# A change to a kernel

A Trainium2 kernel in Tile for eight cores. Each change is traced through the code before it is run; then its result is given, and at the end why.

## The inputs

From the reference program:

~~~python
kernel_name = 'mk_seq_preln_d1_jaxref_r4_77cb8c'
_drawn_inputs = setup_float32
def setup_float32(seed: int=0):
    np.random.seed(seed)
    _w = jnp.asarray
    def _L0_attn_setup():
        import jax, jax.numpy as jnp
        import numpy as np
        BLOCK = 64
        EPS = 1e-06
        def _silu(x):
            return x * jax.nn.sigmoid(x)
        key = jax.random.key(0)
        k1, k2, k3, k4 = jax.random.split(key, 4)
        embed_dim, hidden_dim = (512, 512)
        b, n, h = (2, 1024, 16)
        x = jax.random.normal(k1, (b, n, embed_dim), dtype=jnp.float32)
        slope_rate = jax.random.uniform(k2, (h, 1, 1), dtype=jnp.float32, minval=0.01, maxval=1.0)
        W_qkvu = jax.random.normal(k3, (4 * hidden_dim, embed_dim), dtype=jnp.float32) / np.sqrt(embed_dim)
        W_out = jax.random.normal(k4, (embed_dim, hidden_dim), dtype=jnp.float32) / np.sqrt(hidden_dim)
        return {'x': x, 'slope_rate': slope_rate, 'W_qkvu': W_qkvu, 'W_out': W_out}
    _L0_attn_in = _L0_attn_setup()
    def _L0_ffn_setup():
        import jax, jax.numpy as jnp
        import numpy as np
        HIDDEN = 512
        INTER = 1408
        B, S = (2, 512)
        def _ternary(key, shape):
            return jax.random.randint(key, shape, -1, 2).astype(jnp.float32)
        key = jax.random.key(0)
        ks = jax.random.split(key, 7)
        x = jax.random.normal(ks[0], (B, S, HIDDEN), dtype=jnp.float32)
        gate_w = _ternary(ks[1], (INTER, HIDDEN))
        up_w = _ternary(ks[2], (INTER, HIDDEN))
        down_w = _ternary(ks[3], (HIDDEN, INTER))
        gate_s = jax.random.uniform(ks[4], (INTER,), minval=0.01, maxval=0.1, dtype=jnp.float32)
        up_s = jax.random.uniform(ks[5], (INTER,), minval=0.01, maxval=0.1, dtype=jnp.float32)
        down_s = jax.random.uniform(ks[6], (HIDDEN,), minval=0.01, maxval=0.1, dtype=jnp.float32)
        return {'x': x, 'gate_w': gate_w, 'up_w': up_w, 'down_w': down_w, 'gate_s': gate_s, 'up_s': up_s, 'down_s': down_s}
    _L0_ffn_in = _L0_ffn_setup()
    _d = {'L0_attn_x': _L0_attn_in['x'], 'L0_attn_slope_rate': _L0_attn_in['slope_rate'], 'L0_attn_W_qkvu': _L0_attn_in['W_qkvu'], 'L0_attn_W_out': _L0_attn_in['W_out'], 'L0_ffn_gate_w': _L0_ffn_in['gate_w'], 'L0_ffn_up_w': _L0_ffn_in['up_w'], 'L0_ffn_down_w': _L0_ffn_in['down_w'], 'L0_ffn_gate_s': _L0_ffn_in['gate_s'], 'L0_ffn_up_s': _L0_ffn_in['up_s'], 'L0_ffn_down_s': _L0_ffn_in['down_s']}
    _x0 = _d['L0_attn_x']
    _d['L0_attn_x'] = jax.random.normal(jax.random.fold_in(jax.random.key(0), 1), (4, 1024, 512), dtype=_x0.dtype)
    del _x0
    return _d
def setup_float32(seed=0):
    import zlib
    import numpy as np
    out = dict(_drawn_inputs(seed))
    spreads = {}
    factors = {}
    for name, (base, spread) in spreads.items():
        noise = np.random.default_rng([zlib.crc32(name.encode()), seed]).standard_normal(out[name].shape)
        drawn = base * np.exp(spread * noise) if base else spread * noise
        out[name] = jnp.asarray(drawn.astype(out[name].dtype))
    for name, factor in factors.items():
        out[name] = (out[name] * factor).astype(out[name].dtype)
    return out
def setup_inputs():
    return {k: jnp.asarray(v).astype(jnp.bfloat16) for k, v in setup_float32(0).items()}
~~~

## The kernel

This version passes the check below.

~~~python
from contextlib import ExitStack
from concourse import bass, mybir
from concourse.libnrt import PhysicalAddress, logical_to_physical_core_id
from concourse.replica_groups import get_dma_mask_from_physical
BF = mybir.dt.bfloat16
F32 = mybir.dt.float32
ALU = mybir.AluOpType
ACT = mybir.ActivationFunctionType
POOL = mybir.EngineType.Pool
SP = mybir.EngineType.SP
ALL8 = ("core_a", "core_b", "hbm")
ARMS = 256
ENGINES = {mybir.EngineType.PE, mybir.EngineType.Activation, mybir.EngineType.DVE, POOL, SP}
def input_shard_spec():
    return {
        "L0_attn_x": (("core_a", "core_b"), "hbm", None),
        "L0_attn_W_out": (ALL8, None),
        "L0_ffn_gate_w": (None, ("core_b", "hbm")),
        "L0_ffn_up_w": (None, ("core_b", "hbm")),
        "L0_ffn_down_w": (ALL8, None),
        "L0_ffn_down_s": (ALL8,),
    }
def peer_of(arm, rank):
    logical = arm.logical - arm.logical % 8 + rank
    phys = logical_to_physical_core_id(logical, arm.node_id_4)
    return PhysicalAddress.from_phys(phys, arm.node_id_4)
def kernel(tc, ins, outs):
    nc = tc.nc
    out = outs[0]
    x_in = ins["L0_attn_x"]
    slope = ins["L0_attn_slope_rate"]
    wqkvu = ins["L0_attn_W_qkvu"]
    wout = ins["L0_attn_W_out"]
    gw, uw, dw = ins["L0_ffn_gate_w"], ins["L0_ffn_up_w"], ins["L0_ffn_down_w"]
    gs, us, ds_ = ins["L0_ffn_gate_s"], ins["L0_ffn_up_s"], ins["L0_ffn_down_s"]
    with ExitStack() as es:
        cp = es.enter_context(tc.sbuf_pool(name="const", bufs=1))
        wp = es.enter_context(tc.sbuf_pool(name="work", bufs=4))
        pool = es.enter_context(tc.psum_pool(name="ps", bufs=1))
        pp, sp, st = [0, 1, 2], [3, 4, 5, 6], [7]
        def ct(shape, dt, name, tag=None):
            return cp.tile(shape, dt, name=name, tag=tag or name)
        def ps(dt=F32, ring=pp):
            b = ring.pop(0)
            ring.append(b)
            return pool.tile([128, 512 if dt == F32 else 1024], dt, name="ps", tag=f"b{b}")
        ev1 = ct([128, 8, 512], BF, "ev1")
        ev2 = ct([128, 8, 1664], BF, "ev2")
        ev3 = ct([128, 8, 704], BF, "ev3")
        mine1 = ct([128, 512], BF, "mine1")
        mine2 = ct([128, 1664], BF, "mine2")
        mine3 = ct([128, 704], BF, "mine3")
        sin = ct([128, 128], BF, "sin")
        pieces = [(0, 0, 512), (1, 0, 512), (2, 0, 512), (3, 0, 256), (3, 256, 256)]
        gath = [ct([128, 8, n], BF, f"gath{i}") for i, (_, _, n) in enumerate(pieces)]
        nc.gpsimd.memset(sin[:], 0.0)
        cc = es.enter_context(
            tc.collective(
                replica_groups=[list(range(8))],
                shared_outs=[ev1[:], ev2[:], ev3[:], sin[:]] + [g[:] for g in gath],
                sems=4 + len(pieces),
            )
        )
        s_w1, s_w2, s_w3, s_st, *s_g = cc.sems
        es.enter_context(tc.manual_schedule(engines=ENGINES))
        groups = "R p f -> S p R f"
        wz = ct([128, 512], BF, "wz")
        nc.vector.memset(wz[:], 0.0)
        pw = ps(ring=st)
        def warm_pe(n):
            for _ in range(n):
                nc.tensor.matmul(pw[:], lhsT=wz[:, 0:128], rhs=wz[:], start=True, stop=True)
        warm_pe(9)
        nhalf = ct([128, 1], F32, "nhalf")
        nc.vector.memset(nhalf[:], -0.5)
        ones = ct([128, 1], BF, "ones")
        nc.vector.memset(ones[:], 1.0)
        warm = ct([128, 1], F32, "warm")
        nc.scalar.activation(warm[:], nhalf[:], ACT.Exp)
        xs = ct([128, 4, 512], BF, "xs")
        xv = x_in[0].rearrange("(t p) f -> p t f", p=128)
        wk_n = ct([128, 4, 512], BF, "wk_n")
        wq_n = ct([128, 4, 512], BF, "wq_n")
        qview = wqkvu[0:512, :].rearrange("(m p) f -> p m f", p=128)
        kview = wqkvu[512:1024, :].rearrange("(m p) f -> p m f", p=128)
        slh = ct([16, 1], BF, "slh")
        slb = ct([128, 16], BF, "slb")
        fd = ct([16, 256], BF, "fd")
        mask = ct([128, 16, 128], BF, "mask")
        dtab = ct([128, 4, 130], BF, "dtab")
        nc.sync.dma_start(slh[:], slope[:, :, 0])
        nc.sync.dma_start(xs[:, 0, :], xv[:, 0, :])
        nc.sync.dma_start(
            slb[:], slope[:, :, :].rearrange("h a b -> (h a b)").partition_broadcast(128)
        )
        nc.sync.dma_start(xs[:, 1, :], xv[:, 1, :])
        nc.sync.dma_start(wk_n[:, 0:2, :], kview[:, 0:2, :])
        nc.sync.dma_start(xs[:, 2:4, :], xv[:, 2:4, :])
        nc.sync.dma_start(wk_n[:, 2:4, :], kview[:, 2:4, :])
        dist = ct([16, 129], F32, "dist")
        nc.gpsimd.iota(dist[:], pattern=[[-1, 129]], base=128, channel_multiplier=0,
                       allow_small_or_imprecise_dtypes=True)
        nc.gpsimd.memset(fd[:, 129:256], 0.0)
        nslh = ct([16, 1], F32, "nslh")
        nc.vector.tensor_scalar_mul(nslh[:], slh[:], -1.0)
        nc.scalar.activation(fd[:, 0:129], dist[:], ACT.Exp, scale=nslh[:])
        fdd = tc.dram_tile([16, 256], BF, name="fdd")
        vu = ct([128, 512], BF, "vu")
        gu_n = ct([128, 11, 128], BF, "gu_n")
        wo_n = ct([64, 512], BF, "wo_n")
        dw_n = ct([64, 1408], BF, "dw_n")
        gus = ct([22, 128], BF, "gus")
        dsc = ct([64, 1], BF, "dsc")
        def load_mask(g0, g1):
            src = fdd[:]
            nc.sync.dma_start(
                mask[:, 4 * g0 : 4 * g1, :],
                bass.AP(src.tensor, src.offset + 4 * g0 * 256 + 1,
                        [[1, 128], [256, 4 * (g1 - g0)], [1, 128]]))
        for arm in tc.SwitchCoreId([SP], n=ARMS):
            r = arm.logical % 8
            nc.sync.dma_start(vu[:], wqkvu[1024 + r * 128 : 1152 + r * 128, :])
        nc.sync.dma_start(fdd[:], fd[:])
        nc.sync.dma_start(wq_n[:], qview)
        load_mask(0, 1)
        src = fdd[:]
        for j in range(4):
            nc.sync.dma_start(
                dtab[32 * j : 32 * j + 32, :, :],
                bass.AP(src.tensor, src.offset + j * 256, [[0, 32], [1024, 4], [1, 130]]))
        for arm in tc.SwitchCoreId([SP], n=ARMS):
            r = arm.logical % 8
            nc.sync.dma_start(gu_n[:], (gw if r < 4 else uw)[:, :].rearrange("(j p) f -> p j f", p=128))
        load_mask(1, 2)
        nc.sync.dma_start(wo_n[:], wout[:, :])
        load_mask(2, 4)
        nc.sync.dma_start(dsc[:], ds_[:].unsqueeze(1))
        nc.sync.dma_start(dw_n[:], dw[:, :])
        nc.sync.dma_start(gus[0:11, :], gs[:].rearrange("(j p) -> j p", p=128))
        nc.sync.dma_start(gus[11:22, :], us[:].rearrange("(j p) -> j p", p=128))
        ident = ct([128, 128], BF, "ident")
        nc.gpsimd.memset(ident[:], 0.0)
        nc.gpsimd.affine_select(
            out=ident[:], in_=ident[:], compare_op=ALU.not_equal, fill=1.0,
            base=0, pattern=[[-1, 128]], channel_multiplier=1,
        )
        lamh = ct([128, 16], F32, "lamh")
        lam = ct([128, 4, 4], F32, "lam")
        nc.scalar.activation(lamh[:], slb[:], ACT.Exp, scale=-128.0)
        def chunk_decay():
            nc.gpsimd.memset(lam[:, 0, :], 1.0)
            for j in range(4):
                sl_ = slice(32 * j, 32 * j + 32)
                nc.gpsimd.tensor_copy(
                    lam[sl_, 1, :], lamh[:].rearrange("p (g j) -> p j g", j=4)[sl_, j, :])
            for c in (2, 3):
                nc.gpsimd.tensor_tensor(lam[:, c, :], lam[:, c - 1, :], lam[:, 1, :], ALU.mult)
        warm2 = ct([128, 1], F32, "warm2")
        nc.scalar.activation(warm2[:], nhalf[:], ACT.Silu)
        def evac(eng, dst, src):
            if eng == "v":
                nc.vector.tensor_copy(dst, src)
            else:
                nc.scalar.copy(dst, src)
        def transpose4(src, dst, eng, pool=None):
            p = ps(BF, pool or pp)
            for k in range(4):
                nc.tensor.transpose(
                    p[:, k * 128 : k * 128 + 128], src[:, k * 128 : k * 128 + 128], ident[:]
                )
            evac(eng, dst, p[:, 0:512].rearrange("p (k f) -> p k f", k=4))
        def ln_stats(src):
            bn = wp.tile([128, 1, 6], F32, name="bn", tag="bn")
            nc.vector.bn_stats(bn[:, 0, :], src)
            return ln_final(bn)
        def ln_final(bn):
            mv = wp.tile([128, 2], F32, name="mv", tag="mv")
            rs = wp.tile([128, 1], F32, name="rs", tag="rs")
            nc.vector.bn_aggr(mv[:], bn[:])
            nc.gpsimd.tensor_scalar_add(rs[:], mv[:, 1:2], 1e-5)
            nc.gpsimd.tensor_tensor(rs[:], rs[:], nhalf[:], ALU.pow)
            return mv, rs
        def ln_apply(src, mv, rs):
            xn = wp.tile([128, 512], BF, name="xn", tag="xn")
            nc.vector.tensor_scalar(xn[:], src, mv[:, 0:1], rs[:], ALU.subtract, ALU.mult)
            return xn
        xTh = [ct([128, 4, 256], BF, f"xT{h}") for h in range(2)]
        def xT(k, t0, t1):
            return xTh[t0 // 2][:, k, (t0 % 2) * 128 : (t0 % 2 + t1 - t0) * 128]
        def xT_dst(t):
            return xTh[t // 2][:, :, (t % 2) * 128 : (t % 2 + 1) * 128]
        wkT = ct([128, 4, 512], BF, "wkT")
        wqT = ct([128, 4, 512], BF, "wqT")
        msl = [slice(m * 128, m * 128 + 128) for m in range(4)]
        s1 = [None] * 4
        s1[0] = ln_stats(xs[:, 0, :])
        s1[1] = ln_stats(xs[:, 1, :])
        xn0 = ln_apply(xs[:, 0, :], *s1[0])
        s1[2] = ln_stats(xs[:, 2, :])
        xn1 = ln_apply(xs[:, 1, :], *s1[1])
        s1[3] = ln_stats(xs[:, 3, :])
        xn2 = ln_apply(xs[:, 2, :], *s1[2])
        transpose4(wk_n[:, 0, :], wkT[:, :, msl[0]], "s", sp)
        warm_pe(2)
        transpose4(xn0, xT_dst(0), "s")
        transpose4(wk_n[:, 1, :], wkT[:, :, msl[1]], "s", sp)
        m1 = mine1[:].rearrange("p (k f) -> p k f", k=4)
        transpose4(vu, m1, "s")
        inc1 = cc.remote_dma_broadcast_einops(ev1[:], mine1[:], remote_sem=s_w1, repeat=groups)
        cc.wait_inc(s_w1, inc1, acquire=[ev1[:]])
        transpose4(xn1, xT_dst(1), "v")
        transpose4(wk_n[:, 2, :], wkT[:, :, msl[2]], "s", sp)
        transpose4(wk_n[:, 3, :], wkT[:, :, msl[3]], "s", sp)
        transpose4(wq_n[:, 0, :], wqT[:, :, msl[0]], "s", sp)
        xn3 = ln_apply(xs[:, 3, :], *s1[3])
        transpose4(xn2, xT_dst(2), "v")
        kT = ct([128, 4, 512], BF, "kT")
        qT = ct([128, 4, 512], BF, "qT")
        qd = ct([128, 4, 512], BF, "qd")
        uT = [ct([128, 4, 256], BF, f"uT{h}") for h in range(2)]
        vN = ct([128, 4, 512], BF, "vN")
        kd = ct([128, 4, 512], BF, "kd")
        def proj_mm(p, w, g, t0, t1):
            for k in range(4):
                nc.tensor.matmul(p[:, t0 * 128 : t1 * 128], lhsT=w[:, k, msl[g]],
                                 rhs=xT(k, t0, t1), start=k == 0, stop=k == 3)
        def proj(w, dst, g):
            p = ps()
            proj_mm(p, w, g, 0, 2)
            proj_mm(p, w, g, 2, 4)
            nc.scalar.activation(dst[:, g, :], p[:], ACT.Silu)
        def qdecay(g, eng=nc.gpsimd):
            eng.tensor_tensor(
                qd[:, g, :].rearrange("p (c m) -> p c m", c=4),
                qT[:, g, :].rearrange("p (c m) -> p c m", c=4),
                dtab[:, g, 127::-1].unsqueeze(1).to_broadcast([128, 4, 128]), ALU.mult)
        gusT = ct([128, 22], F32, "gusT")
        dsf = ct([64, 1], F32, "dsf")
        dd = ct([64, 64], BF, "dd")
        def share_out():
            p = ps(ring=st)
            for k in range(4):
                nc.tensor.matmul(p[:, k * 64 : k * 64 + 64], lhsT=wo_n[:, msl[k]],
                                 rhs=ident[0:64, 0:64], start=True, stop=True)
            nc.scalar.copy(mine2[:, 1408:1664], p[:, 0:256])
        def share2():
            for j0, j1 in ((0, 6), (6, 11)):
                p = ps(BF)
                for j in range(j0, j1):
                    nc.tensor.transpose(p[:, (j - j0) * 128 : (j - j0) * 128 + 128],
                                        gu_n[:, j, :], ident[:])
                nc.scalar.copy(mine2[:, j0 * 128 : j1 * 128], p[:, 0 : (j1 - j0) * 128])
            inc2 = cc.remote_dma_broadcast_einops(ev2[:], mine2[:], remote_sem=s_w2, repeat=groups)
            cc.wait_inc(s_w2, inc2, acquire=[ev2[:]])
        def ffn_scales():
            p = ps(BF)
            nc.tensor.transpose(p[:, 0:22], gus[:], ident[0:22, 0:22])
            nc.scalar.copy(gusT[:], p[:, 0:22])
        def share3():
            for j0, j1 in ((0, 8), (8, 11)):
                p = ps()
                for j in range(j0, j1):
                    nc.tensor.matmul(p[:, (j - j0) * 64 : (j - j0) * 64 + 64],
                                     lhsT=dw_n[:, j * 128 : j * 128 + 128],
                                     rhs=dd[:], start=True, stop=True)
                nc.scalar.copy(mine3[:, j0 * 64 : j1 * 64], p[:, 0 : (j1 - j0) * 64])
        def send3():
            inc3 = cc.remote_dma_broadcast_einops(ev3[:], mine3[:], remote_sem=s_w3, repeat=groups)
            cc.wait_inc(s_w3, inc3, acquire=[ev3[:]])
        P = [None] * 16
        def scores(g):
            banks = [ps(ring=sp) for _ in range(4)]
            for c in range(4):
                for j in range(4):
                    sl_ = slice(32 * j, 32 * j + 32)
                    nc.tensor.matmul(banks[j][:, msl[c]], lhsT=kT[sl_, g, msl[c]],
                                     rhs=qT[sl_, g, msl[c]], start=True, stop=True)
            for j in range(4):
                pt = cp.tile([128, 4, 128], BF, name="P", tag=f"P{4 * g + j}")
                src = banks[j][:].rearrange("p (c m) -> p c m", c=4)
                if j == 3:
                    raw = wp.tile([128, 4, 128], BF, name="raw", tag="raw", bufs=4)
                    nc.scalar.copy(raw[:], src)
                    src = raw[:]
                nc.vector.tensor_tensor(
                    pt[:], src, mask[:, 4 * g + j, ::-1].unsqueeze(1).to_broadcast([128, 4, 128]),
                    ALU.mult)
                P[4 * g + j] = pt
        def vproj(t):
            p = ps()
            for k in range(4):
                nc.tensor.matmul(p[:], lhsT=xT(k, t, t + 1), rhs=ev1[:, 0:4, msl[k]],
                                 start=k == 0, stop=k == 3)
            nc.scalar.copy(vN[:, t, :], p[:])
        kdT = ct([128, 4, 512], BF, "kdT")
        def kdecay(g):
            nc.gpsimd.tensor_tensor(
                kdT[:, g, :].rearrange("p (c m) -> p c m", c=4),
                kT[:, g, :].rearrange("p (c m) -> p c m", c=4),
                dtab[:, g, 1:129].unsqueeze(1).to_broadcast([128, 4, 128]), ALU.mult)
        def ktrans(t):
            p = ps(BF)
            for g in range(4):
                nc.tensor.transpose(p[:, msl[g]], kdT[:, g, msl[t]], ident[:])
            nc.scalar.copy(kd[:, t, :], p[:, 0:512])
        pk0, pq0, pk1 = ps(), ps(), ps()
        proj_mm(pk0, wkT, 0, 0, 2)
        proj_mm(pk1, wkT, 1, 0, 2)
        transpose4(xn3, xT_dst(3), "v", sp)
        proj_mm(pq0, wqT, 0, 0, 2)
        proj_mm(pk0, wkT, 0, 2, 4)
        nc.scalar.activation(kT[:, 0, :], pk0[:], ACT.Silu)
        proj_mm(pq0, wqT, 0, 2, 4)
        nc.scalar.activation(qT[:, 0, :], pq0[:], ACT.Silu)
        proj_mm(pk1, wkT, 1, 2, 4)
        nc.scalar.activation(kT[:, 1, :], pk1[:], ACT.Silu)
        del pk0, pq0, pk1
        def wtrans(w_n, w_t, m):
            transpose4(w_n[:, m, :], w_t[:, :, msl[m]], "v", pp)
        L = ct([128, 4, 128], F32, "L")
        fs = ct([128, 128], BF, "fs")
        tmp = ct([128, 128], F32, "tmp")
        def b3(a):
            return a.rearrange("p (g e) -> p g e", g=4)
        pa = None
        def states(c):
            for g in range(4):
                for j in range(4):
                    h = 4 * g + j
                    nc.tensor.matmul(
                        pa[32 * j : 32 * j + 32, c * 128 + g * 32 : c * 128 + g * 32 + 32],
                        lhsT=kd[:, c, h * 32 : h * 32 + 32], rhs=vN[:, c, h * 32 : h * 32 + 32],
                        start=True, stop=True)
        lam1 = lam[:, 1, :].unsqueeze(2).to_broadcast([128, 4, 32])
        def chain_mul(c):
            nc.vector.tensor_tensor(b3(tmp[:]), b3(L[:, c, :]), lam1, ALU.mult)
        def chain(c):
            if c == 0:
                nc.vector.tensor_copy(L[:, 1, :], pa[:, msl[0]])
            else:
                dst = L[:, c + 1, :] if c < 3 else fs[:]
                nc.vector.tensor_tensor(dst, tmp[:], pa[:, msl[c]], ALU.add)
            if c < 3:
                chain_mul(c + 1)
        def uproj(half, g):
            p = ps()
            for k in range(4):
                nc.tensor.matmul(p[:, 0:256], lhsT=ev1[:, 4 + g, msl[k]], rhs=xTh[half][:, k, :],
                                 start=k == 0, stop=k == 3)
            nc.scalar.mul(uT[half][:, g, :], p[:, 0:256], 512.0 ** 0.5)
        wtrans(wq_n, wqT, 1)
        kdecay(0)
        kdecay(1)
        scores(0)
        proj(wkT, kT, 2)
        kdecay(2)
        proj(wkT, kT, 3)
        kdecay(3)
        proj(wqT, qT, 1)
        wtrans(wq_n, wqT, 2)
        wtrans(wq_n, wqT, 3)
        share_out()
        scores(1)
        share2()
        pa = ps(ring=st)
        chunk_decay()
        proj(wqT, qT, 2)
        qdecay(0)
        qdecay(1)
        vproj(0)
        ktrans(0)
        ktrans(1)
        scores(2)
        qdecay(2)
        vproj(1)
        states(0)
        chain(0)
        ktrans(2)
        ktrans(3)
        vproj(2)
        states(1)
        chain(1)
        nc.gpsimd.tensor_copy(dsf[:], dsc[:])
        nc.gpsimd.tensor_scalar_mul(dd[:], ident[0:64, 0:64], dsf[:, 0:1])
        vproj(3)
        states(2)
        chain(2)
        proj(wqT, qT, 3)
        states(3)
        chain(3)
        for arm in tc.SwitchCoreId([POOL], n=ARMS):
            r = arm.logical % 8
            if r % 2 == 0:
                to = peer_of(arm, r + 1)
                cc.remote_dma(sin[:], fs[:], remote_sem=s_st, pid=to.pnc, routing_id=to.rid,
                              dma_engine_mask=get_dma_mask_from_physical(arm.pa.phys, to.phys))
            else:
                cc.wait_inc(s_st, 16, acquire=[sin[:]])
        qdecay(3, nc.vector)
        uproj(0, 0)
        scores(3)
        for g in range(1, 4):
            uproj(0, g)
        uproj(1, 0)
        S = ct([128, 4, 128], F32, "S")
        Sb = ct([128, 4, 128], BF, "Sb")
        def scaled_state():
          nc.vector.tensor_tensor(
            S[:, 1:4, :].rearrange("p c (g e) -> p c g e", g=4),
            b3(sin[:]).unsqueeze(1).to_broadcast([128, 3, 4, 32]),
            lam[:, 1:4, :].unsqueeze(3).to_broadcast([128, 3, 4, 32]), ALU.mult)
        def total_state():
          nc.vector.tensor_tensor(Sb[:, 1:4, :], S[:, 1:4, :], L[:, 1:4, :], ALU.add)
        def part(t, c0, n):
            return t[:].rearrange("p a b -> p (a b)")[:, c0 * 512 : c0 * 512 + n * 4].rearrange(
                "p (a b) -> p a b", a=4)
        uo = [part(wk_n, c, 128) for c in range(4)]
        osq = [part(wq_n, c, 128) for c in range(4)]
        x1 = ct([128, 4, 512], F32, "x1")
        x2T = [part(wkT, t, 128) for t in range(4)]
        p0a, p0b = ps(ring=sp), ps(ring=st)
        po = [None] + [ps(ring=sp) for _ in range(3)]
        def po_at(c, g):
            if c:
                return po[c][:, msl[g]]
            return (p0a if g < 2 else p0b)[:, msl[g % 2]]
        def av(c):
            for g in range(4):
                for j in range(4):
                    h = 4 * g + j
                    nc.tensor.matmul(po_at(c, g)[32 * j : 32 * j + 32],
                                     lhsT=vN[:, c, h * 32 : h * 32 + 32], rhs=P[h][:, c, :],
                                     start=g == 0 or (c == 0 and g == 2), stop=False)
        def inter(c):
            for g in range(4):
                for j in range(4):
                    sl_ = slice(32 * j, 32 * j + 32)
                    nc.tensor.matmul(po_at(c, g)[sl_],
                                     lhsT=(Sb[:, c, :] if c else sin[:])[sl_, g * 32 : g * 32 + 32], rhs=qd[sl_, g, msl[c]],
                                     start=False, stop=g == 3 or (c == 0 and g == 1),
                                     tile_position=(32 * j, 32 * j))
        def halves(c):
            if c:
                return [(slice(0, 4), po[c][:].rearrange("p (g m) -> p g m", g=4))]
            return [(slice(0, 2), p0a[:, 0:256].rearrange("p (g m) -> p g m", g=2)),
                    (slice(2, 4), p0b[:, 0:256].rearrange("p (g m) -> p g m", g=2))]
        def square(c, h=0):
            gs_, pv = halves(c)[h]
            nc.scalar.activation(osq[c][:, gs_, :], pv, ACT.Square)
        def gated(c, h=0):
            gs_, pv = halves(c)[h]
            nc.vector.tensor_tensor(uo[c][:, gs_, :], pv, uT[c // 2][:, gs_, msl[c % 2]], ALU.mult)
        rmss = [None] * 4
        def rms(t):
            pr = ps()
            for g in range(4):
                nc.tensor.matmul(pr[:, 0:1], lhsT=osq[t][:, g, :], rhs=ones[:],
                                 start=g == 0, stop=g == 3)
            r = wp.tile([128, 1], F32, name="rms", tag="rms")
            nc.vector.tensor_scalar_add(r[:], pr[:, 0:1], 512e-6)
            nc.gpsimd.tensor_tensor(r[:], r[:], nhalf[:], ALU.pow)
            rmss[t] = r
        lnd = [None] * 4
        def outproj(t, c0=0, n=512, pool=None):
            p = ps(ring=pool or pp)
            for g in range(4):
                a = 1408 + g * 64
                nc.tensor.matmul(p[:, 0:n], lhsT=uo[t][:, g, :],
                                 rhs=ev2[:, c0 // 64 : (c0 + n) // 64, a : a + 64],
                                 start=g == 0, stop=g == 3)
            return p
        def resid(t, p, c0=0, n=512):
            nc.vector.scalar_tensor_tensor(x1[:, t, c0 : c0 + n], p[:, 0:n], rmss[t][:],
                                           xs[:, t, c0 : c0 + n], ALU.mult, ALU.add)
        def stats2(t):
            lnd[t] = ln_stats(x1[:, t, :])
        def ln2(t):
            lnd[t] = ln_apply(x1[:, t, :], *lnd[t])
        def ln2_act(t):
            mv, rs = lnd[t]
            xn = wp.tile([128, 512], BF, name="xn", tag="xn")
            nb = wp.tile([128, 1], F32, name="nb", tag="nb")
            nc.gpsimd.tensor_tensor(nb[:], mv[:, 0:1], rs[:], ALU.mult)
            nc.gpsimd.tensor_scalar_mul(nb[:], nb[:], -1.0)
            nc.scalar.activation(xn[:], x1[:, t, :], ACT.Identity, bias=nb[:], scale=rs[:])
            lnd[t] = xn
        def trans2(t):
            transpose4(lnd[t], x2T[t], "s")
        av(0)
        av(1)
        scaled_state()
        inter(0)
        gated(0, 0)
        square(0, 1)
        gated(0, 1)
        square(0, 0)
        total_state()
        uproj(1, 1)
        ffn_scales()
        rms(0)
        q0a = outproj(0, 0, 256)
        q0b = outproj(0, 256, 256)
        inter(1)
        square(1)
        bn0 = wp.tile([128, 2, 6], F32, name="bn0", tag="bn0")
        resid(0, q0a, 0, 256)
        nc.vector.bn_stats(bn0[:, 0, :], x1[:, 0, 0:256])
        resid(0, q0b, 256, 256)
        nc.vector.bn_stats(bn0[:, 1, :], x1[:, 0, 256:512])
        lnd[0] = ln_final(bn0)
        gated(1)
        uproj(1, 2)
        uproj(1, 3)
        share3()
        send3()
        ln2(0)
        rms(1)
        av(2)
        inter(2)
        square(2)
        p1a = outproj(1, 0, 256)
        trans2(0)
        p1b = outproj(1, 256, 256)
        gated(2)
        sp.insert(3, 7)
        hd = [ct([128, 11, 128], BF, f"hd{t}") for t in range(4)]
        def gate_up(t, j):
            p = ps(ring=sp)
            for w in range(2):
                for k in range(4):
                    nc.tensor.matmul(p[:, msl[w]],
                                     lhsT=ev2[:, 4 * w + k, j * 128 : j * 128 + 128],
                                     rhs=x2T[t][:, k, :], start=k == 0, stop=k == 3)
            sg = wp.tile([128, 128], BF, name="sg", tag="sg")
            nc.scalar.activation(sg[:], p[:, 0:128], ACT.Silu, scale=gusT[:, j : j + 1])
            nc.vector.scalar_tensor_tensor(hd[t][:, j, :], p[:, 128:256], gusT[:, 11 + j : 12 + j],
                                           sg[:], ALU.mult, ALU.mult)
        pend = {}
        ov = out[:, :, :].rearrange("b (h t p) f -> p t (b h) f", h=2, t=4)
        def down(i):
            t, c0, n = pieces[i]
            p = ps()
            for j in range(11):
                nc.tensor.matmul(p[:, 0:n], lhsT=hd[t][:, j, :],
                                 rhs=ev3[:, c0 // 64 : (c0 + n) // 64, j * 64 : j * 64 + 64],
                                 start=j == 0, stop=j == 10)
                if t < 3 and j == 4:
                    trans2(t + 1)
            y = wp.tile([128, n], BF, name="y", tag=f"y{i}", bufs=1)
            nc.vector.tensor_tensor(y[:], p[:, 0:n], x1[:, t, c0 : c0 + n], ALU.add)
            for arm in tc.SwitchCoreId([POOL, SP], n=ARMS):
                r = arm.logical % 8
                to = peer_of(arm, 0)
                if r != 0:
                    cc.remote_dma(gath[i][:, r, :], y[:], remote_sem=s_g[i], pid=to.pnc,
                                  routing_id=to.rid,
                                  dma_engine_mask=get_dma_mask_from_physical(arm.pa.phys, to.phys))
                else:
                    n_in = 0
                    for q in range(1, 8):
                        n_in += bin(get_dma_mask_from_physical(
                            peer_of(arm, q).phys, arm.pa.phys)).count("1")
                    cc.wait_inc(s_g[i], n_in, acquire=[gath[i][:]])
                    nc.sync.dma_start(ov[:, t, 0, c0 : c0 + n], y[:])
                    nc.sync.dma_start(ov[:, t, 1:8, c0 : c0 + n], gath[i][:, 1:8, :])
        for t in range(4):
            for j in range(11):
                gate_up(t, j)
                n = t + 1
                if t == 0 and j == 0:
                    av(3)
                    inter(3)
                    square(3)
                    gated(3)
                elif 0 < t < 3 and j == 0:
                    rms(n)
                elif 0 < t < 3 and j == 1:
                    pend[n] = outproj(n)
                elif t < 3 and j == (3 if t else 2):
                    if t == 0:
                        resid(1, p1a, 0, 256)
                        resid(1, p1b, 256, 256)
                    else:
                        resid(n, pend.pop(n))
                elif t < 3 and j == (5 if t else 3):
                    stats2(n)
                elif t < 3 and j == 9:
                    ln2_act(n)
            down(t)
        down(4)
~~~

## The check

Each version is built for the chip and then run in the instruction-level simulator with its race detector on. The run must end, and the outputs must be finite and agree with the reference within bounds. A version can fail by a data race, a semaphore race, a deadlock, NaN or inf, wrong values, a read of memory that it has not written, or a refusal by the build. The simulator fills memory that was never written with NaN and refuses most reads of bytes that still belong to an earlier tile. Tile gives a tile its slot at its first write; tiles of one tag take their slots in the order in which the code first writes them, while other ready work may be reordered; a deadlock over slots is found when the kernel is built.

## Change 1, to the kernel above

~~~diff
--- before.py
+++ after.py
@@ -44,10 +44,10 @@
             b = ring.pop(0)
             ring.append(b)
             return pool.tile([128, 512 if dt == F32 else 1024], dt, name="ps", tag=f"b{b}")
-        ev1 = ct([128, 8, 512], BF, "ev1")
+        ev1 = ct([128, 8, 704], BF, "ev1")
         ev2 = ct([128, 8, 1664], BF, "ev2")
         ev3 = ct([128, 8, 704], BF, "ev3")
-        mine1 = ct([128, 512], BF, "mine1")
+        mine1 = ct([128, 704], BF, "mine1")
         mine2 = ct([128, 1664], BF, "mine2")
         mine3 = ct([128, 704], BF, "mine3")
         sin = ct([128, 128], BF, "sin")
@@ -81,22 +81,29 @@
         xv = x_in[0].rearrange("(t p) f -> p t f", p=128)
         wk_n = ct([128, 4, 512], BF, "wk_n")
         wq_n = ct([128, 4, 512], BF, "wq_n")
-        qview = wqkvu[0:512, :].rearrange("(m p) f -> p m f", p=128)
         kview = wqkvu[512:1024, :].rearrange("(m p) f -> p m f", p=128)
         slh = ct([16, 1], BF, "slh")
         slb = ct([128, 16], BF, "slb")
         fd = ct([16, 256], BF, "fd")
         mask = ct([128, 16, 128], BF, "mask")
         dtab = ct([128, 4, 130], BF, "dtab")
+        nc.sync.dma_start(xs[:, 0, :], xv[:, 0, :])
         nc.sync.dma_start(slh[:], slope[:, :, 0])
-        nc.sync.dma_start(xs[:, 0, :], xv[:, 0, :])
+        nc.sync.dma_start(xs[:, 1, :], xv[:, 1, :])
+        nc.sync.dma_start(wk_n[:, 0:2, :], kview[:, 0:2, :])
+        nc.sync.dma_start(xs[:, 2:4, :], xv[:, 2:4, :])
+        vu = ct([128, 512], BF, "vu")
+        wqs = ct([48, 512], BF, "wqs")
+        for arm in tc.SwitchCoreId([SP], n=ARMS):
+            r = arm.logical % 8
+            nc.sync.dma_start(vu[:], wqkvu[1024 + r * 128 : 1152 + r * 128, :])
+            nc.sync.dma_start(
+                wqs[:], wqkvu[128:512, :].rearrange("(g r i) f -> g r i f", g=3, r=8)[:, r, :, :])
+        nc.sync.dma_start(wk_n[:, 2:4, :], kview[:, 2:4, :])
+        nc.sync.dma_start(wq_n[:, 0, :], wqkvu[0:128, :])
         nc.sync.dma_start(
             slb[:], slope[:, :, :].rearrange("h a b -> (h a b)").partition_broadcast(128)
         )
-        nc.sync.dma_start(xs[:, 1, :], xv[:, 1, :])
-        nc.sync.dma_start(wk_n[:, 0:2, :], kview[:, 0:2, :])
-        nc.sync.dma_start(xs[:, 2:4, :], xv[:, 2:4, :])
-        nc.sync.dma_start(wk_n[:, 2:4, :], kview[:, 2:4, :])
         dist = ct([16, 129], F32, "dist")
         nc.gpsimd.iota(dist[:], pattern=[[-1, 129]], base=128, channel_multiplier=0,
                        allow_small_or_imprecise_dtypes=True)
@@ -105,7 +112,6 @@
         nc.vector.tensor_scalar_mul(nslh[:], slh[:], -1.0)
         nc.scalar.activation(fd[:, 0:129], dist[:], ACT.Exp, scale=nslh[:])
         fdd = tc.dram_tile([16, 256], BF, name="fdd")
-        vu = ct([128, 512], BF, "vu")
         gu_n = ct([128, 11, 128], BF, "gu_n")
         wo_n = ct([64, 512], BF, "wo_n")
         dw_n = ct([64, 1408], BF, "dw_n")
@@ -117,11 +123,7 @@
                 mask[:, 4 * g0 : 4 * g1, :],
                 bass.AP(src.tensor, src.offset + 4 * g0 * 256 + 1,
                         [[1, 128], [256, 4 * (g1 - g0)], [1, 128]]))
-        for arm in tc.SwitchCoreId([SP], n=ARMS):
-            r = arm.logical % 8
-            nc.sync.dma_start(vu[:], wqkvu[1024 + r * 128 : 1152 + r * 128, :])
         nc.sync.dma_start(fdd[:], fd[:])
-        nc.sync.dma_start(wq_n[:], qview)
         load_mask(0, 1)
         src = fdd[:]
         for j in range(4):
@@ -190,7 +192,7 @@
         def xT_dst(t):
             return xTh[t // 2][:, :, (t % 2) * 128 : (t % 2 + 1) * 128]
         wkT = ct([128, 4, 512], BF, "wkT")
-        wqT = ct([128, 4, 512], BF, "wqT")
+        wqT = [ct([128, 4, 128], BF, f"wqT{g}") for g in range(4)]
         msl = [slice(m * 128, m * 128 + 128) for m in range(4)]
         s1 = [None] * 4
         s1[0] = ln_stats(xs[:, 0, :])
@@ -204,14 +206,17 @@
         warm_pe(2)
         transpose4(xn0, xT_dst(0), "s")
         transpose4(wk_n[:, 1, :], wkT[:, :, msl[1]], "s", sp)
-        m1 = mine1[:].rearrange("p (k f) -> p k f", k=4)
-        transpose4(vu, m1, "s")
+        p = ps(BF)
+        for k in range(4):
+            nc.tensor.transpose(p[:, msl[k]], vu[:, msl[k]], ident[:])
+        for k in range(4):
+            nc.tensor.transpose(p[:, 512 + k * 48 : 560 + k * 48], wqs[:, msl[k]], ident[0:48, 0:48])
+        nc.scalar.copy(mine1[:], p[:, 0:704])
         inc1 = cc.remote_dma_broadcast_einops(ev1[:], mine1[:], remote_sem=s_w1, repeat=groups)
         cc.wait_inc(s_w1, inc1, acquire=[ev1[:]])
         transpose4(xn1, xT_dst(1), "v")
         transpose4(wk_n[:, 2, :], wkT[:, :, msl[2]], "s", sp)
         transpose4(wk_n[:, 3, :], wkT[:, :, msl[3]], "s", sp)
-        transpose4(wq_n[:, 0, :], wqT[:, :, msl[0]], "s", sp)
         xn3 = ln_apply(xs[:, 3, :], *s1[3])
         transpose4(xn2, xT_dst(2), "v")
         kT = ct([128, 4, 512], BF, "kT")
@@ -220,9 +225,17 @@
         uT = [ct([128, 4, 256], BF, f"uT{h}") for h in range(2)]
         vN = ct([128, 4, 512], BF, "vN")
         kd = ct([128, 4, 512], BF, "kd")
+        def wk_at(g, k):
+            return wkT[:, k, msl[g]]
+        def wq_at(g, k):
+            return wqT[g][:, k, :]
+        def wq_gather(g):
+            nc.vector.tensor_copy(
+                wqT[g][:].rearrange("p k (r i) -> p r k i", r=8),
+                ev1[:, :, 512:704].rearrange("p r (k g i) -> p r g k i", k=4, g=3)[:, :, g - 1, :, :])
         def proj_mm(p, w, g, t0, t1):
             for k in range(4):
-                nc.tensor.matmul(p[:, t0 * 128 : t1 * 128], lhsT=w[:, k, msl[g]],
+                nc.tensor.matmul(p[:, t0 * 128 : t1 * 128], lhsT=w(g, k),
                                  rhs=xT(k, t0, t1), start=k == 0, stop=k == 3)
         def proj(w, dst, g):
             p = ps()
@@ -304,19 +317,18 @@
                 nc.tensor.transpose(p[:, msl[g]], kdT[:, g, msl[t]], ident[:])
             nc.scalar.copy(kd[:, t, :], p[:, 0:512])
         pk0, pq0, pk1 = ps(), ps(), ps()
-        proj_mm(pk0, wkT, 0, 0, 2)
-        proj_mm(pk1, wkT, 1, 0, 2)
+        proj_mm(pk0, wk_at, 0, 0, 2)
+        transpose4(wq_n[:, 0, :], wqT[0][:], "s", sp)
         transpose4(xn3, xT_dst(3), "v", sp)
-        proj_mm(pq0, wqT, 0, 0, 2)
-        proj_mm(pk0, wkT, 0, 2, 4)
+        proj_mm(pk1, wk_at, 1, 0, 2)
+        proj_mm(pq0, wq_at, 0, 0, 2)
+        proj_mm(pk0, wk_at, 0, 2, 4)
         nc.scalar.activation(kT[:, 0, :], pk0[:], ACT.Silu)
-        proj_mm(pq0, wqT, 0, 2, 4)
+        proj_mm(pq0, wq_at, 0, 2, 4)
         nc.scalar.activation(qT[:, 0, :], pq0[:], ACT.Silu)
-        proj_mm(pk1, wkT, 1, 2, 4)
+        proj_mm(pk1, wk_at, 1, 2, 4)
         nc.scalar.activation(kT[:, 1, :], pk1[:], ACT.Silu)
         del pk0, pq0, pk1
-        def wtrans(w_n, w_t, m):
-            transpose4(w_n[:, m, :], w_t[:, :, msl[m]], "v", pp)
         L = ct([128, 4, 128], F32, "L")
         fs = ct([128, 128], BF, "fs")
         tmp = ct([128, 128], F32, "tmp")
@@ -348,23 +360,23 @@
                 nc.tensor.matmul(p[:, 0:256], lhsT=ev1[:, 4 + g, msl[k]], rhs=xTh[half][:, k, :],
                                  start=k == 0, stop=k == 3)
             nc.scalar.mul(uT[half][:, g, :], p[:, 0:256], 512.0 ** 0.5)
-        wtrans(wq_n, wqT, 1)
         kdecay(0)
         kdecay(1)
         scores(0)
-        proj(wkT, kT, 2)
+        proj(wk_at, kT, 2)
         kdecay(2)
-        proj(wkT, kT, 3)
+        wq_gather(1)
+        proj(wk_at, kT, 3)
         kdecay(3)
-        proj(wqT, qT, 1)
-        wtrans(wq_n, wqT, 2)
-        wtrans(wq_n, wqT, 3)
+        proj(wq_at, qT, 1)
+        wq_gather(2)
+        wq_gather(3)
         share_out()
         scores(1)
         share2()
         pa = ps(ring=st)
         chunk_decay()
-        proj(wqT, qT, 2)
+        proj(wq_at, qT, 2)
         qdecay(0)
         qdecay(1)
         vproj(0)
@@ -385,7 +397,7 @@
         vproj(3)
         states(2)
         chain(2)
-        proj(wqT, qT, 3)
+        proj(wq_at, qT, 3)
         states(3)
         chain(3)
         for arm in tc.SwitchCoreId([POOL], n=ARMS):
~~~

### Trace

1. The diff, hunk by hunk:
 - `ev1` grows to [128, 8, 704] and `mine1` to [128, 704].
 - `qview` goes. SP loads are reordered, `vu` is declared and loaded earlier, and a new `wqs` [48, 512] is loaded in the same switch. Only `wq_n[:, 0, :]` is loaded, and `slb` moves later.
 - The old `vu` declaration, its switch and the full `wq_n` load go.
 - `wqT` becomes four tiles [128, 4, 128].
 - The `vu` transpose becomes eight transposes into one bf16 bank, with one copy to `mine1`. The `wq_n[:, 0, :]` transpose moves later.
 - `wk_at`, `wq_at` and `wq_gather` are new, and `proj_mm` calls `w(g, k)`.
 - The opening projections are reordered and `wtrans` goes.
 - Three `wq_gather` calls replace three `wtrans` calls.

2. Do the gathered Q rows land in the right places? Row `128 + 128*g' + 16*r + i` of `wqkvu` is selected by `"(g r i) f -> g r i f"` with g=3, r=8, i=16. On core r, `wqs` partition `16*g' + i` holds it. The transpose for k puts it at `p[:, 512 + 48*k + 16*g' + i]`. The first k=0 range is 512:560, k=1 is 560:608, and k=3 is 656:704. `wq_gather(g)` reads `ev1[:, R, 512 + 48*k + 16*(g-1) + i]` into `wqT[g][:, k, 16*R + i]`. For g=1, R=0, i=0 that is row 128; for g=3, R=7, i=15 it is row 511. The mapping is exact.

3. Does the `wqs` DMA have matching shapes? The destination is [48, 512] and the source is [3, 16, 512]. Both have 24576 elements in the same order. Every other local load in the code has equal shapes. Whether the builder takes equal counts with different ranks is not on the printed lines, and the Trainium skill does not say. The destination takes its partitions from dim 0 alone, which is legal. This stays a small build risk.

4. Does the combined transpose fit its bank? 704 bf16 elements are 1408 bytes in a 2048-byte bank. The k pieces start at 1024 + 96*k bytes, multiples of 4, with even length 48. The Trainium skill's PSUM page says pairs of 2-byte elements then land at their own addresses, and that these transposes overwrite without accumulating. So the four later transposes do not disturb the first four. `ident[0:48, 0:48]` matches 48 input partitions. `nc.scalar.copy(mine1[:], p[:, 0:704])` covers all of `mine1` before the broadcast.

5. Are the `ev1` reads ordered? `cc.wait_inc(s_w1, inc1, acquire=[ev1[:]])` stays directly after the broadcast, and `inc1` comes from the call with the new size. `wq_gather` is a tracked VectorE read of `ev1` after that acquire. `vproj` and `uproj` read columns 0:512, written in the same k*128 layout as before. No semaphore or wait was removed.

6. Could engine order form a cycle? VectorE meets `wq_gather(1)` after the multiplies of `scores(0)`. It waits for every core's `mine1`, which needs PE transposes, a ScalarE copy and a Pool send, all earlier in the code. Nothing before the send needs the gather. `proj(wq_at, qT, 1)` follows the gather on PE. The order is acyclic.

7. PSUM rings: the new `p` takes one `pp` slot, as the old `transpose4(vu, ...)` did. `pk0, pq0, pk1` take all three `pp` banks. The moved `wq_n` transpose still comes after four `wk_n` transposes on `sp` and before `xn3`, so that rotation is the same. Three `pp` uses by `wtrans` vanish, one full turn of three. No bank is held across.

8. Unwritten bytes? `wq_n[:, 1:4, :]` is no longer loaded. Its only later use is `osq`, which aliases `wq_n`, and `square(c)` writes it before `rms(c)` reads it. `wqT[0]` is written by the moved transpose before `proj_mm(pq0, wq_at, 0, 0, 2)`. `slb` is loaded before `lamh` reads it. These close.

9. Space: growth is 3072 (`ev1`) + 384 (`mine1`) + 1024 (`wqs`) = 4480 bytes per partition; four `wqT` tiles still total 4096. Is there room? Const pool, each tile rounded up to 32 bytes:
 - `ev1` 11264, `ev2` 26624, `ev3` 11264, `mine1..3` 1408+3328+1408, `sin` 256, `gath` 32768: 88320.
 - `wz` 1024, `nhalf`/`ones`/`warm` 96, `xs`/`wk_n`/`wq_n` 12288, `slh`/`slb` 64, `fd` 512, `mask` 4096, `dtab` 1056: 107456.
 - `vu` 1024, `wqs` 1024, `dist` 544, `nslh` 32, `gu_n` 2816, `wo_n` 1024, `dw_n` 2816, `gus` 256, `dsc` 32: 117024.
 - `ident` 256, `lamh`/`lam` 128, `warm2` 32, `xT` 4096, `wkT`/`wqT` 8192: 129728.
 - `kT`/`qT`/`qd` 12288, `uT` 4096, `vN` 4096, `kd` 4096, `gusT`/`dsf`/`dd` 256, `kdT` 4096: 158656.
 - `P0..P15` 16384, `L` 2048, `fs` 256, `tmp` 512, `S` 2048, `Sb` 1024, `x1` 8192, `hd` 11264: 200384.

10. Work pool: `bn`, `mv`, `rs`, `rms`, `nb` take 128 each, 640; `bn0` 256; `xn` 4096; `raw` 4096; `sg` 1024; `y0..y4` 4096. That is 14208, for a total of 214592. The Trainium skill's SBUF page gives 224 KiB active less 16 KiB of DMA descriptor scratch, about 208 KiB, or 212992 bytes. Before the change the total was 210112, which fits with 2880 spare. Afterwards it is 1600 over. Rounding does not account for this: the small tiles' padding is well under 1600 bytes. Both pools stay open together and every const tag has its own slot, so nothing overlaps.

11. Weighing: indexing, ordering, rings and waits all close, and the riskiest new read, `wq_gather` on `ev1`, is closed by the acquire. The byte total exceeds the usable space on every schedule, and it would be met at allocation, before any run. The rank mismatch on the `wqs` load would also be met at the build. The remaining doubt is whether the usable figure is exactly 208 KiB. The forecast is a refusal for lack of SBUF.

Verdict before the run: the build refuses it (chance of passing: 30 in 100).

### Result

The version was refused by the build.

~~~text
ValueError: Not enough space for pool "work" with 13.875 kb per partition, max_allocated=0 in MemoryType.SB. There was 12.15625 kb per partition left
Pool allocated at kernel.py:47
~~~

## Trying a fix

Step 10 found it: its 14208 bytes are the message's 13.875 kb for "work", against 12.15625 kb left, so 1760 bytes are missing. The change leaves `wq_n[:, 1:4, :]` idle until `osq`; placing `wqs` and `vu` there frees 2048 bytes without shrinking the broadcast.

~~~diff
--- before.py
+++ after.py
@@ -93,11 +93,11 @@
         nc.sync.dma_start(wk_n[:, 0:2, :], kview[:, 0:2, :])
         nc.sync.dma_start(xs[:, 2:4, :], xv[:, 2:4, :])
-        vu = ct([128, 512], BF, "vu")
-        wqs = ct([48, 512], BF, "wqs")
+        vu = wq_n[:, 3, :]
+        wqs = wq_n[0:48, 1, :]
         for arm in tc.SwitchCoreId([SP], n=ARMS):
             r = arm.logical % 8
-            nc.sync.dma_start(vu[:], wqkvu[1024 + r * 128 : 1152 + r * 128, :])
+            nc.sync.dma_start(vu, wqkvu[1024 + r * 128 : 1152 + r * 128, :])
             nc.sync.dma_start(
-                wqs[:], wqkvu[128:512, :].rearrange("(g r i) f -> g r i f", g=3, r=8)[:, r, :, :])
+                wqs, wqkvu[128:512, :].rearrange("(g r i) f -> g r i f", g=3, r=8)[:, r, :, :])
         nc.sync.dma_start(wk_n[:, 2:4, :], kview[:, 2:4, :])
         nc.sync.dma_start(wq_n[:, 0, :], wqkvu[0:128, :])
~~~

Two const slots of 1024 bytes go, so "work" fits with 288 bytes spare. Slots 0, 1 and 3 of `wq_n` are disjoint, and `square` overwrites them only after the transposes have read them, which Tile orders. The remaining risk is a fault hidden behind the refusal, such as the unequal ranks of the `wqs` load, which is unchanged. A pass is likely. Chance of passing: 84 in 100.

The patched version passed the check.

The run confirms that the patched version builds and passes the whole check; it was not run on a chip. The patch cures the fault, since two separate slots of `const` go and the new `ev1` and `mine1` widths stay. The unequal ranks of the `wqs` load, named as a risk, passed too. Nothing of the change is given up.

## Why change 1 failed

The rule that decides is the message's: a pool must fit in what is left per partition. Each tag of `const` holds its full slot while both pools are open, whether or not all of the tile is loaded. The sizes come from the code.

Before the change, `wqs` did not exist, and `ev1` and `mine1` were narrower, which left 2720 bytes spare.

On a chip. The build refuses this version, so no program exists and nothing reaches a chip.

The trace in hindsight. The forecast was right, with the right cause; steps 9 and 10 decided it. Step 9's 200384 and step 10's 14208 recount correctly, and the message confirms the latter.

Step 10 is false in "1600 over": the shortage is 1760. Its "2880 spare" was 2720. Both came from taking "212992 bytes" as usable. The message with the recounted `const` total gives 200384 + 12448 = 212832, which is 160 less; nothing printed says what takes those 160 bytes.

Step 3's doubt about loading [3, 16, 512] into `wqs`, and step 11's statement that the mismatch "would also be met at the build", rested on a guess about the builder. The patched version keeps that source and a [48, 512] destination and passes, so the pair is accepted. The gathers, rings and waits it keeps passed with it.

To carry over. When a change widens a buffer or adds a tile in a nearly full SBUF, add up all open pools in padded bytes. Check whether a tile whose load was cut still holds its full size because a later alias uses it.
